# Moving the final residual add of the expert stage from the Vector engine to GpSimd, interleaved with the inverse-root service

A Trainium2 kernel in raw Bass, reviewed for correctness before it was run.

## The reference

~~~python
import numpy as np
import jax
import jax.numpy as jnp
def _softmax(x, axis=-1):
    return jax.nn.softmax(x, axis=axis)
def _gelu(x):
    return jax.nn.gelu(x, approximate=True)
def _silu(x):
    return jax.nn.silu(x)
def _sigmoid(x):
    return jax.nn.sigmoid(x)
def _layernorm(x, axis=-1, eps=1e-05):
    m = jnp.mean(x, axis=axis, keepdims=True)
    v = jnp.var(x, axis=axis, keepdims=True)
    return (x - m) / jnp.sqrt(v + eps)
def _scatter_add(tgt, idx, src, axis=0):
    return tgt.at[idx].add(src)
def _segment_sum(src, seg, n):
    return jax.ops.segment_sum(src, seg, n)
kernel_name = 'mk_sandwich_d2_jaxref_r4_1eff1b'
def setup_inputs(seed: int=0):
    np.random.seed(seed)
    _w = jnp.asarray
    def _L0_attn_setup():
        import math
        import jax, jax.numpy as jnp
        import numpy as np
        H = 16
        LAYER_POS = 12
        LAM_INIT = 0.8 - 0.6 * math.exp(-0.3 * (LAYER_POS - 1))
        LN_EPS = 1e-05
        def _heads(t, B, S, h, d):
            return t.reshape(B, S, h, d).transpose(0, 2, 1, 3)
        key = jax.random.key(seed)
        ks = jax.random.split(key, 12)
        B, S, E = (2, 512, 256)
        d = E // H
        w = 0.02
        return {'x': jax.random.normal(ks[0], (B, S, E), jnp.float32), 'Wq1': jax.random.normal(ks[1], (E, E), jnp.float32) * w, 'Wq2': jax.random.normal(ks[2], (E, E), jnp.float32) * w, 'Wk1': jax.random.normal(ks[3], (E, E), jnp.float32) * w, 'Wk2': jax.random.normal(ks[4], (E, E), jnp.float32) * w, 'Wv': jax.random.normal(ks[5], (E, 2 * E), jnp.float32) * w, 'Wo': jax.random.normal(ks[6], (2 * E, E), jnp.float32) * w, 'lq1': jax.random.normal(ks[7], (H, d), jnp.float32) * 0.1, 'lk1': jax.random.normal(ks[8], (H, d), jnp.float32) * 0.1, 'lq2': jax.random.normal(ks[9], (H, d), jnp.float32) * 0.1, 'lk2': jax.random.normal(ks[10], (H, d), jnp.float32) * 0.1}
    _L0_attn_in = _L0_attn_setup()
    def _L0_ffn_setup():
        import jax, jax.numpy as jnp
        import numpy as np
        EMB = 256
        FF = 4 * EMB
        def _ternary(w):
            scale = jnp.maximum(jnp.mean(jnp.abs(w)), 1e-08)
            w_t = jnp.clip(jnp.round(w / scale), -1.0, 1.0)
            return w + jax.lax.stop_gradient(w_t - w)
        key = jax.random.key(seed)
        kx, k1, k2, kb1, kb2 = jax.random.split(key, 5)
        x = jax.random.normal(kx, (4, 512, EMB), dtype=jnp.float32)
        lim1 = 1.0 / np.sqrt(EMB)
        lim2 = 1.0 / np.sqrt(FF)
        W1 = jax.random.uniform(k1, (FF, EMB), jnp.float32, -lim1, lim1)
        b1 = jax.random.uniform(kb1, (FF,), jnp.float32, -lim1, lim1)
        W2 = jax.random.uniform(k2, (EMB, FF), jnp.float32, -lim2, lim2)
        b2 = jax.random.uniform(kb2, (EMB,), jnp.float32, -lim2, lim2)
        return {'x': x, 'W1': W1, 'b1': b1, 'W2': W2, 'b2': b2}
    _L0_ffn_in = _L0_ffn_setup()
    def _L1_attn_setup():
        import jax, jax.numpy as jnp
        import numpy as np
        from jax import lax
        B, T, D = (8, 1024, 256)
        H, K = (16, 15)
        def _forward(inputs, W1, b1, W2, b2, conv_shared_weight):
            h = jnp.einsum('btd,de->bte', inputs, W1) + b1
            a, g = jnp.split(h, 2, axis=-1)
            x = a * jax.nn.sigmoid(g)
            w = jax.nn.softmax(conv_shared_weight, axis=-1)
            r = D // H
            filt = jnp.repeat(w.T.reshape(-1), r).reshape(K, D)
            filt = filt[:, None, :]
            conv = lax.conv_general_dilated(x, filt, window_strides=(1,), padding='SAME', dimension_numbers=('NHC', 'HIO', 'NHC'), feature_group_count=D)
            return jnp.einsum('btd,de->bte', conv, W2) + b2
        key = jax.random.key(seed)
        k0, k1, k2, k3 = jax.random.split(key, 4)
        scale1 = 1.0 / np.sqrt(D)
        return {'inputs': jax.random.normal(k0, (B, T, D), dtype=jnp.float32), 'W1': jax.random.normal(k1, (D, 2 * D), dtype=jnp.float32) * scale1, 'b1': jnp.zeros((2 * D,), dtype=jnp.float32), 'W2': jax.random.normal(k2, (D, D), dtype=jnp.float32) * scale1, 'b2': jnp.zeros((D,), dtype=jnp.float32), 'conv_shared_weight': jax.random.normal(k3, (H, K), dtype=jnp.float32)}
    _L1_attn_in = _L1_attn_setup()
    def _L1_ffn_setup():
        import jax, jax.numpy as jnp
        import numpy as np
        DIM = 256
        E = 16
        TOPK = 2
        G = 4
        TOPK_G = 2
        INTER = 128
        N_SHARED = 2
        ROUTE_SCALE = 1.0
        def _gate(xf, gate_w, gate_b):
            scores = xf @ gate_w.T
            scores = jax.nn.softmax(scores.astype(jnp.float32), axis=-1)
            orig = scores
            scores = scores + gate_b
            T = xf.shape[0]
            sg = scores.reshape(T, G, E // G)
            group_scores = jax.lax.top_k(sg, 2)[0].sum(-1)
            _, gidx = jax.lax.top_k(group_scores, TOPK_G)
            keep = jax.nn.one_hot(gidx, G).sum(axis=1) > 0
            sg = jnp.where(keep[:, :, None], sg, -jnp.inf)
            scores = sg.reshape(T, E)
            _, idx = jax.lax.top_k(scores, TOPK)
            weights = jnp.take_along_axis(orig, idx, axis=1)
            weights = (weights * ROUTE_SCALE).astype(xf.dtype)
            return (weights, idx)
        key = jax.random.key(seed)
        ks = jax.random.split(key, 16)
        s = lambda fan_in: 1.0 / np.sqrt(fan_in)
        inp = {'x': jax.random.normal(ks[0], (4, 256, DIM), dtype=jnp.float32), 'gate_w': jax.random.normal(ks[1], (E, DIM), dtype=jnp.float32) * s(DIM), 'gate_b': jnp.zeros((E,), dtype=jnp.float32), 'We1': jax.random.normal(ks[2], (E, DIM, INTER), dtype=jnp.float32) * s(DIM), 'be1': jnp.zeros((E, INTER), dtype=jnp.float32), 'We2': jax.random.normal(ks[3], (E, INTER, DIM), dtype=jnp.float32) * s(INTER), 'be2': jnp.zeros((E, DIM), dtype=jnp.float32), 'We3': jax.random.normal(ks[4], (E, DIM, INTER), dtype=jnp.float32) * s(DIM), 'be3': jnp.zeros((E, INTER), dtype=jnp.float32), 'ws1': jax.random.normal(ks[5], (DIM, N_SHARED * INTER), dtype=jnp.float32) * s(DIM), 'bs1': jnp.zeros((N_SHARED * INTER,), dtype=jnp.float32), 'ws2': jax.random.normal(ks[6], (N_SHARED * INTER, DIM), dtype=jnp.float32) * s(N_SHARED * INTER), 'bs2': jnp.zeros((DIM,), dtype=jnp.float32), 'ws3': jax.random.normal(ks[7], (DIM, N_SHARED * INTER), dtype=jnp.float32) * s(DIM), 'bs3': jnp.zeros((N_SHARED * INTER,), dtype=jnp.float32)}
        return inp
    _L1_ffn_in = _L1_ffn_setup()
    _d = {'L0_attn_x': _L0_attn_in['x'], 'L0_attn_Wq1': _L0_attn_in['Wq1'], 'L0_attn_Wq2': _L0_attn_in['Wq2'], 'L0_attn_Wk1': _L0_attn_in['Wk1'], 'L0_attn_Wk2': _L0_attn_in['Wk2'], 'L0_attn_Wv': _L0_attn_in['Wv'], 'L0_attn_Wo': _L0_attn_in['Wo'], 'L0_attn_lq1': _L0_attn_in['lq1'], 'L0_attn_lk1': _L0_attn_in['lk1'], 'L0_attn_lq2': _L0_attn_in['lq2'], 'L0_attn_lk2': _L0_attn_in['lk2'], 'L0_ffn_W1': _L0_ffn_in['W1'], 'L0_ffn_b1': _L0_ffn_in['b1'], 'L0_ffn_W2': _L0_ffn_in['W2'], 'L0_ffn_b2': _L0_ffn_in['b2'], 'L1_attn_W1': _L1_attn_in['W1'], 'L1_attn_b1': _L1_attn_in['b1'], 'L1_attn_W2': _L1_attn_in['W2'], 'L1_attn_b2': _L1_attn_in['b2'], 'L1_attn_conv_shared_weight': _L1_attn_in['conv_shared_weight'], 'L1_ffn_gate_w': _L1_ffn_in['gate_w'], 'L1_ffn_gate_b': _L1_ffn_in['gate_b'], 'L1_ffn_We1': _L1_ffn_in['We1'], 'L1_ffn_be1': _L1_ffn_in['be1'], 'L1_ffn_We2': _L1_ffn_in['We2'], 'L1_ffn_be2': _L1_ffn_in['be2'], 'L1_ffn_We3': _L1_ffn_in['We3'], 'L1_ffn_be3': _L1_ffn_in['be3'], 'L1_ffn_ws1': _L1_ffn_in['ws1'], 'L1_ffn_bs1': _L1_ffn_in['bs1'], 'L1_ffn_ws2': _L1_ffn_in['ws2'], 'L1_ffn_bs2': _L1_ffn_in['bs2'], 'L1_ffn_ws3': _L1_ffn_in['ws3'], 'L1_ffn_bs3': _L1_ffn_in['bs3']}
    _x0 = _d['L0_attn_x']
    _d['L0_attn_x'] = jax.random.normal(jax.random.fold_in(jax.random.key(seed), 1), (8, 1024, 256), dtype=_x0.dtype)
    del _x0
    return _d
def reference(L0_attn_x, L0_attn_Wq1, L0_attn_Wq2, L0_attn_Wk1, L0_attn_Wk2, L0_attn_Wv, L0_attn_Wo, L0_attn_lq1, L0_attn_lk1, L0_attn_lq2, L0_attn_lk2, L0_ffn_W1, L0_ffn_b1, L0_ffn_W2, L0_ffn_b2, L1_attn_W1, L1_attn_b1, L1_attn_W2, L1_attn_b2, L1_attn_conv_shared_weight, L1_ffn_gate_w, L1_ffn_gate_b, L1_ffn_We1, L1_ffn_be1, L1_ffn_We2, L1_ffn_be2, L1_ffn_We3, L1_ffn_be3, L1_ffn_ws1, L1_ffn_bs1, L1_ffn_ws2, L1_ffn_bs2, L1_ffn_ws3, L1_ffn_bs3):
    def _L0_attn_ref(x, Wq1, Wq2, Wk1, Wk2, Wv, Wo, lq1, lk1, lq2, lk2):
        import math
        import jax, jax.numpy as jnp
        import numpy as np
        H = 16
        LAYER_POS = 12
        LAM_INIT = 0.8 - 0.6 * math.exp(-0.3 * (LAYER_POS - 1))
        LN_EPS = 1e-05
        def _heads(t, B, S, h, d):
            return t.reshape(B, S, h, d).transpose(0, 2, 1, 3)
        B, S, E = x.shape
        d = E // H
        scale = 1.0 / math.sqrt(d)
        q1 = _heads(x @ Wq1, B, S, H, d)
        q2 = _heads(x @ Wq2, B, S, H, d)
        k1 = _heads(x @ Wk1, B, S, H, d)
        k2 = _heads(x @ Wk2, B, S, H, d)
        v = _heads(x @ Wv, B, S, H, 2 * d)
        causal = jnp.tril(jnp.ones((S, S), dtype=bool))
        neg_inf = jnp.float32(-jnp.inf)
        s1 = jnp.einsum('bhqd,bhkd->bhqk', q1, k1) * scale
        s2 = jnp.einsum('bhqd,bhkd->bhqk', q2, k2) * scale
        a1 = jax.nn.softmax(jnp.where(causal, s1, neg_inf), axis=-1)
        a2 = jax.nn.softmax(jnp.where(causal, s2, neg_inf), axis=-1)
        lam = jnp.exp(jnp.sum(lq1 * lk1, axis=-1)) - jnp.exp(jnp.sum(lq2 * lk2, axis=-1)) + LAM_INIT
        comb = a1 - lam[None, :, None, None] * a2
        out = jnp.einsum('bhqk,bhkv->bhqv', comb, v)
        mu = jnp.mean(out, axis=-1, keepdims=True)
        var = jnp.mean(jnp.square(out - mu), axis=-1, keepdims=True)
        normed = (out - mu) * jax.lax.rsqrt(var + LN_EPS)
        scaled = normed * (1.0 - LAM_INIT)
        merged = scaled.transpose(0, 2, 1, 3).reshape(B, S, 2 * E)
        return merged @ Wo
    def _L0_ffn_ref(x, W1, b1, W2, b2):
        import jax, jax.numpy as jnp
        import numpy as np
        EMB = 256
        FF = 4 * EMB
        def _ternary(w):
            scale = jnp.maximum(jnp.mean(jnp.abs(w)), 1e-08)
            w_t = jnp.clip(jnp.round(w / scale), -1.0, 1.0)
            return w + jax.lax.stop_gradient(w_t - w)
        h = jnp.einsum('bsd,fd->bsf', x, _ternary(W1)) + b1
        h = jax.nn.gelu(h, approximate=False)
        out = jnp.einsum('bsf,df->bsd', h, _ternary(W2)) + b2
        return out
    def _L1_attn_ref(inputs, W1, b1, W2, b2, conv_shared_weight):
        import jax, jax.numpy as jnp
        import numpy as np
        from jax import lax
        B, T, D = (8, 1024, 256)
        H, K = (16, 15)
        def _forward(inputs, W1, b1, W2, b2, conv_shared_weight):
            h = jnp.einsum('btd,de->bte', inputs, W1) + b1
            a, g = jnp.split(h, 2, axis=-1)
            x = a * jax.nn.sigmoid(g)
            w = jax.nn.softmax(conv_shared_weight, axis=-1)
            r = D // H
            filt = jnp.repeat(w.T.reshape(-1), r).reshape(K, D)
            filt = filt[:, None, :]
            conv = lax.conv_general_dilated(x, filt, window_strides=(1,), padding='SAME', dimension_numbers=('NHC', 'HIO', 'NHC'), feature_group_count=D)
            return jnp.einsum('btd,de->bte', conv, W2) + b2
        return _forward(inputs, W1, b1, W2, b2, conv_shared_weight)
    def _L1_ffn_ref(x, gate_w, gate_b, We1, be1, We2, be2, We3, be3, ws1, bs1, ws2, bs2, ws3, bs3):
        import jax, jax.numpy as jnp
        import numpy as np
        DIM = 256
        E = 16
        TOPK = 2
        G = 4
        TOPK_G = 2
        INTER = 128
        N_SHARED = 2
        ROUTE_SCALE = 1.0
        def _gate(xf, gate_w, gate_b):
            scores = xf @ gate_w.T
            scores = jax.nn.softmax(scores.astype(jnp.float32), axis=-1)
            orig = scores
            scores = scores + gate_b
            T = xf.shape[0]
            sg = scores.reshape(T, G, E // G)
            group_scores = jax.lax.top_k(sg, 2)[0].sum(-1)
            _, gidx = jax.lax.top_k(group_scores, TOPK_G)
            keep = jax.nn.one_hot(gidx, G).sum(axis=1) > 0
            sg = jnp.where(keep[:, :, None], sg, -jnp.inf)
            scores = sg.reshape(T, E)
            _, idx = jax.lax.top_k(scores, TOPK)
            weights = jnp.take_along_axis(orig, idx, axis=1)
            weights = (weights * ROUTE_SCALE).astype(xf.dtype)
            return (weights, idx)
        shape = x.shape
        xf = x.reshape(-1, DIM)
        weights, idx = _gate(xf, gate_w, gate_b)
        combine = (jax.nn.one_hot(idx, E, dtype=xf.dtype) * weights[..., None]).sum(1)
        h1 = jnp.einsum('td,edi->tei', xf, We1) + be1
        h3 = jnp.einsum('td,edi->tei', xf, We3) + be3
        h = jax.nn.silu(h1) * h3
        yo = jnp.einsum('tei,eid->ted', h, We2) + be2
        y = jnp.einsum('te,ted->td', combine, yo)
        z = jax.nn.silu(xf @ ws1 + bs1) * (xf @ ws3 + bs3) @ ws2 + bs2
        return (y + z).reshape(shape)
    x = L0_attn_x
    x = x + _layernorm(_L0_attn_ref(_layernorm(x, axis=-1), L0_attn_Wq1, L0_attn_Wq2, L0_attn_Wk1, L0_attn_Wk2, L0_attn_Wv, L0_attn_Wo, L0_attn_lq1, L0_attn_lk1, L0_attn_lq2, L0_attn_lk2), axis=-1)
    x = x + _layernorm(_L0_ffn_ref(_layernorm(x, axis=-1), L0_ffn_W1, L0_ffn_b1, L0_ffn_W2, L0_ffn_b2), axis=-1)
    x = x + _layernorm(_L1_attn_ref(_layernorm(x, axis=-1), L1_attn_W1, L1_attn_b1, L1_attn_W2, L1_attn_b2, L1_attn_conv_shared_weight), axis=-1)
    x = x + _layernorm(_L1_ffn_ref(_layernorm(x, axis=-1), L1_ffn_gate_w, L1_ffn_gate_b, L1_ffn_We1, L1_ffn_be1, L1_ffn_We2, L1_ffn_be2, L1_ffn_We3, L1_ffn_be3, L1_ffn_ws1, L1_ffn_bs1, L1_ffn_ws2, L1_ffn_bs2, L1_ffn_ws3, L1_ffn_bs3), axis=-1)
    return x
_drawn_inputs = setup_inputs
def setup_inputs(seed=0):
    import zlib
    import numpy as np
    out = dict(_drawn_inputs(seed))
    spreads = {'L1_attn_b1': (0.0, 0.1),
     'L1_attn_b2': (0.0, 0.1),
     'L1_ffn_gate_b': (0.0, 0.1),
     'L1_ffn_be1': (0.0, 0.648),
     'L1_ffn_be2': (0.0, 0.39),
     'L1_ffn_be3': (0.0, 0.676),
     'L1_ffn_bs1': (0.0, 0.1),
     'L1_ffn_bs2': (0.0, 0.1),
     'L1_ffn_bs3': (0.0, 0.1)}
    factors = {'L0_ffn_b1': 24.651, 'L0_ffn_b2': 64.0}
    for name, (base, spread) in spreads.items():
        noise = np.random.default_rng([zlib.crc32(name.encode()), seed]).standard_normal(out[name].shape)
        drawn = base * np.exp(spread * noise) if base else spread * noise
        out[name] = jnp.asarray(drawn.astype(out[name].dtype))
    for name, factor in factors.items():
        out[name] = (out[name] * factor).astype(out[name].dtype)
    return out
~~~

## The kernel before

This version passed the check below.

Parts that the change does not touch are left out, as marked.

~~~python
import math
from collections import namedtuple
from contextlib import ExitStack
import concourse.bass as bass
from concourse import mybir
F32, BF16, U32, F32R = mybir.dt.float32, mybir.dt.bfloat16, mybir.dt.uint32, mybir.dt.float32r
ALU, ACT, AX = mybir.AluOpType, mybir.ActivationFunctionType, mybir.AxisListType
P = 128
B, S, E = 8, 1024, 256
H, D = 16, 16
VD = 2 * D
VC = VD
VO = VD + 1
EC = E // P
GT = 4
GN = GT * P
G = B * S // GN
GB = S // GN
SB = S // P
MATS = 4
FF = 4 * E
FM = FF // P
K = 15
PAD = K // 2
CW = P - 2 * PAD
CNT = -(-S // CW)
ZL = 2 * P
NE, NG, INTER, NSH = 16, 4, 128, 2
NX = NE + NSH
EPG = NE // NG
TT = 2 * P
EPS = 1e-5
LAM_INIT = 0.8 - 0.6 * math.exp(-0.3 * (12 - 1))
MASKED = -1e30
BIG = 1e30
# ... lines 36 to 74 left out
class Mem:
    def __init__(self, nc, ctx, tag):
        self.nc, self.ctx, self.tag, self.own = nc, ctx, tag, []
    def sb(self, name, shape, dt=F32):
        return self.ctx.enter_context(self.nc.sbuf_tensor(f"{self.tag}_{name}", shape, dt))
    def ps(self, name, shape=(P, 512)):
        return self.ctx.enter_context(self.nc.psum_tensor(f"{self.tag}_{name}", list(shape), F32))
    def sem(self, name):
        self.own.append(self.nc.semaphore(f"{self.tag}_{name}").__enter__())
# ... lines 84 to 86 left out
def cleared(nc, *mems):
# ... lines 88 to 93 left out
    for one in own:
        nc.release_semaphore(one)
# ... lines 96 to 104 left out
def prepare(nc, ctx, I, C, total):
# ... lines 106 to 118 left out
    PARTS, THRESHOLDS, FILTERS = 3, 6, 24
# ... lines 120 to 240 left out
def project(nc, ctx, I, C, pre, tp, x_in, parts, values):
    NQ = MATS * EC
    NT = G * NQ
    STATS_AT, NORM_AT, TURN_AT, REST_AT = 0, 2, 4, 6
    SUM_AT, TERN_AT = 3, 5
# ... lines 246 to 248 left out
    xh, xl = m.sb("xh", [P, 2, EC, GN]), m.sb("xl", [P, 2, EC, GN])
    stats, mv, var, rstd = m.sb("stats", [P, GT, 6]), m.sb("mv", [P, GT, 2]), m.sb("var", [P, GT]), m.sb("rstd", [P, GT])
    pt = m.sb("pt", [P, NQ, 3, GN], BF16)
    rest = m.sb("rest", [P, 4, GN])
    vs = m.sb("vs", [P, 2, H, GT, VC])
    TQ = 4
    TW = EC * FF // TQ
# ... lines 256 to 296 left out
    def gpsimd(pool):
# ... lines 298 to 300 left out
        def rstd_of(g):
            pool.wait_ge(var_ready, g + 1)
            nc.gpsimd.tensor_tensor(rstd[:], var[:], C["neghalf"][:, 0:GT], ALU.pow).then_inc(rstd_ready, 1)
        def ternary(n, q):
            w, exact = (C[k][:].rearrange("p c n -> p (c n)")[:, q * TW:(q + 1) * TW] for k in (("w1t", "w1r"), ("w2t", "w2r"))[n])
# ... lines 306 to 321 left out
    def vector(v):
        st = Chain(v, stat, 2 * GT)
        def statistics(g):
            st.turn(g)
            v.wait_ge(x_loaded[g % 2], 16 * (g // 2 + 1))
            mean_var(v, st, C["go"], lambda t: x[:, g % 2, t], stats, mv, GT)
            v.tensor_scalar(var[:], mv[:, :, 1], EPS, None, ALU.add).then_inc(var_ready, 1)
        def norm(g):
            v.wait_ge(rstd_ready, g + 1)
            if g:
                v.wait_ge(tp_ready, g * EC)
            for t in range(GT):
                ins = v.tensor_scalar(xn[:, t], x[:, g % 2, t], mv[:, t, 0:1], rstd[:, t:t + 1], ALU.subtract, ALU.mult)
            ins.then_inc(xn_ready, 1)
        def x_rest(g):
# ... lines 337 to 460 left out
def attend(nc, keep, first, I, C, parts, values, heads):
    PARTS6 = [(0, 0), (0, 1), (1, 0), (1, 1), (0, 2), (2, 0)]
    KR = len(PARTS6) * D
    SL = 4
    T = B * H // 2
    HB = GN // P
    SCALE = 1.0 / math.sqrt(D)
    VR = VC - 1
    R, NB, NS = 6, 4, 3
    GROUPS = [(half, j, max(0, j - HB * half) * P) for half in (1, 0) for j in range(HB * (half + 1))]
    NGR = len(GROUPS)
    BLOCKS = [(a, mp) for a in range(2) for mp in range(2)]
    NST = NGR * len(BLOCKS)
    DIAG = [g for g, (half, j, off) in enumerate(GROUPS) if j >= HB * half]
    SUMS = [HB * 2, NGR]
# ... lines 476 to 480 left out
    ITEMS = [(a, item) for a in range(2) for item in items(a)]
    NI = len(ITEMS)
    NM = 4 * SB
    RING = [("max", n) for n in range(NI)]
    for before, step in ((2, ("rows", 0)), (3, ("turn", 1)), (27, ("turn", 0))):
        RING.insert(before, step)
    RING_AT = [23, 24, 27, 27, 29, 29, 29, 31, 32, 34, 34, 34, 34, 36, 37, 37, 39, 42, 42, 45, 46, 46, 48, 49,
               51, 51, 53, 54, 55, 55, 58, 59, 60, 61, 62, 63, 66, 66, 67, 67, 68]
    PV_AT = [9, 16, 21, 24, 30, 34, 36, 37, 40, 43, 50, 53]
    COPY_AT = [37, 54]
    SCALE_AT, PARTS_AT = 2, 3
# ... lines 492 to 495 left out
    RING_NO = {}
# ... lines 497 to 503 left out
    with ExitStack() as ctx:
# ... lines 505 to 528 left out
        LOADS = 16 * (2 * len(PARTS6) * 2 + 1)
        PLACED = 16 * 6
# ... lines 531 to 782 left out
class Power:
# ... lines 784 to 789 left out
    def ask(self, v, ins, k):
        self.request(ins)
        self.receive(v, k)
    def serve(self, nc, pool, var, rstd, k):
        pool.wait_ge(self.asked, self.before + k + 1)
        nc.gpsimd.tensor_tensor(rstd, var, self.C["neghalf"][:, 0:var.shape[1]], ALU.pow).then_inc(self.told, 1)
def power_order():
    order = ["a", "b", "a", "b"]
# ... lines 798 to 800 left out
def turn_order():
    HC = H * VD // P
# ... lines 803 to 810 left out
def merge_and_ffn(nc, ctx, early, I, C, heads, x_in, x_out, batch_stored):
    HC = H * VD // P
    NTP = HC + EC
# ... lines 814 to 818 left out
    hf, ht, hl = m.sb("hf", [P, FM, GN]), m.sb("ht", [P, FM, GN]), m.sb("hl", [P, FM, GN])
    yn, yb, yf, xo = m.sb("yn", [P, GT, E]), m.sb("yb", [P, GT, E]), m.sb("yf", [P, GT, E]), m.sb("xo", [P, 2, GT, E])
    stats, mv = m.sb("stats", [P, 3, GT, 6]), m.sb("mv", [P, 3, GT, 2])
    var, rstd, nmr = m.sb("var", [P, 3, GT]), m.sb("rstd", [P, 3, GT]), m.sb("nmr", [P, 3, GT])
    tp, hp, ya, yo = ([m.ps(f"{n}{i}") for i in range(2)] for n in ("tp", "hp", "ya", "yo"))
    h_loaded, x_loaded, x_stored = m.sems("h_loaded", 2), m.sems("x_loaded", 2), m.sems("x_stored", 2)
    (own_steps, tp_ready, tp_copied, ya_ready, ya_scale, ya_read, x1_ready, x1_scale, xn_ready,
     xl_ready, hid_ready, gelu_done, lo_ready, yo_ready, yo_read, y_scale, yf_ready, out_ready) = (m.sem(n) for n in (
        "own_steps", "tp_ready", "tp_copied", "ya_ready", "ya_scale", "ya_read", "x1_ready", "x1_scale",
        "xn_ready", "xl_ready", "hid_ready", "gelu_done", "lo_ready", "yo_ready", "yo_read", "y_scale", "yf_ready", "out_ready"))
    power = Power(C, 0)
    chunks, before, last = turn_order()
    def turned(g, c):
# ... lines 832 to 849 left out
    def sync(sp):
        def store(g):
            sp.wait_ge(out_ready, g + 1)
            sp.dma_start(at(og, g), xo[:, g % 2]).then_inc(x_stored[g % 2], 16)
        for g in range(G):
            if g + 4 < G:
# ... lines 856 to 863 left out
        for r in range(2):
            sp.wait_ge(x_stored[r], 16 * G // 2)
    def gpsimd(pool, first, end):
        for k, work in enumerate(power_order()):
            if first <= k < end:
                n = "abc".index(work)
                power.serve(nc, pool, var[:, n], rstd[:, n], k)
    def tensor(pe):
        pe.wait_ge(C["s_ffn"], 48)
# ... lines 873 to 940 left out
    def scalar(act):
# ... lines 942 to 948 left out
        def scaled(dst, src, n, t):
            return act.activation(dst, src, ACT.Identity, bias=nmr[:, n, t:t + 1], scale=rstd[:, n, t:t + 1])
        def norm_merged(g):
            act.wait_ge(ya_scale, g + 1)
            if g:
                act.wait_ge(x1_ready, g)
            for t in range(GT):
                scaled(yn[:, t], ya[t // 2][:, t % 2 * E:(t % 2 + 1) * E], 0, t).then_inc(ya_read, 1)
        def norm_x(g):
            act.wait_ge(x1_scale, g + 1)
# ... lines 959 to 963 left out
        def norm_out(g):
            act.wait_ge(y_scale, g + 1)
            if g:
                act.wait_ge(out_ready, g)
            for t in range(GT):
                ins = scaled(yf[:, t], yb[:, t], 2, t)
# ... lines 970 to 1000 left out
    def vector(v):
        own = Chain(v, own_steps)
        def spread(n, src):
            mean_var(v, own, C["go"], src, stats[:, n], mv[:, n], GT)
            power.request(v.tensor_scalar(var[:, n], mv[:, n, :, 1], EPS, None, ALU.add))
        def scales(n, k, ready):
            power.receive(v, k)
            v.scalar_tensor_tensor(out=nmr[:, n], in0=mv[:, n, :, 0], scalar=-1.0, in1=rstd[:, n], op0=ALU.mult, op1=ALU.mult).then_inc(ready, 1)
        def merged_stats(g):
            v.wait_ge(ya_ready, (g + 1) * GT)
            spread(0, lambda t: ya[t // 2][:, t % 2 * E:(t % 2 + 1) * E])
        def merged_add(g):
            v.wait_ge(ya_read, 4 * (g + 1))
            v.wait_ge(x_loaded[g % 2], 16 * (g // 2 + 1))
            if g >= 3:
                v.wait_ge(out_ready, g - 2)
            v.tensor_tensor(x1[:, g % 3], xs[:, g % 2], yn[:], ALU.add).then_inc(x1_ready, 1)
            v.wait_ge(x1_ready, g + 1)
            spread(1, lambda t: x1[:, g % 3, t])
# ... lines 1020 to 1026 left out
        def finish_stats(g):
# ... lines 1028 to 1034 left out
            spread(2, lambda t: yb[:, t])
        def finish(g):
            v.wait_ge(yf_ready, g + 1)
            if g >= 2:
                v.wait_ge(x_stored[g % 2], 16 * (g // 2))
            v.tensor_tensor(xo[:, g % 2], x1[:, g % 3], yf[:], ALU.add).then_inc(out_ready, 1)
        nth = {}
        for k, work in enumerate(power_order()):
# ... lines 1043 to 1051 left out
        for g in range(G):
# ... lines 1053 to 1065 left out
            if g:
                finish(g - 1)
            low_part(g, 7)
            if ahead:
# ... lines 1070 to 1074 left out
        scales(2, nth["c", G - 1], y_scale)
        finish(G - 1)
    return Stage(m, sync, gpsimd, tensor, scalar, vector, (load_first, load_next))
def project_attend_ffn(nc, I, C, parts, values, heads, x_in, x_out):
    FIRST = 2
# ... lines 1080 to 1155 left out
def convolve(nc, I, C, x_in, x_out):
    XC = CNT * CW + 2 * PAD
    XB = 4
    HC = P // D
    GROUPS = [(c, s) for c in range(EC) for s in ((0, 3), (3, 6), (6, HC))]
    NGR = len(GROUPS)
    TP = CNT // 3
    order, place, nth = conv_turns()
    with ExitStack() as ctx:
# ... lines 1165 to 1176 left out
        stats, mv = m.sb("stats", [P, 2, SB, 6]), m.sb("mv", [P, 2, SB, 2])
        var, rstd, nmr = m.sb("var", [P, 2, SB]), m.sb("rstd", [P, 2, SB]), m.sb("nmr", [P, 2, SB])
        tp, gp, cv, yo = ([m.ps(f"{n}{i}") for i in range(2)] for n in ("tp", "gp", "cv", "yo"))
        x_loaded, x_stored = m.sems("x_loaded", XB), m.sems("x_stored", XB)
        w1_loaded, band_loaded, w2_loaded = m.sem("w1_loaded"), m.sem("band_loaded"), m.sem("w2_loaded")
        (pads, w1_round, w1_rest, bias_steps, in_steps, out_steps, in_scale, out_scale, xn_ready, x_turned, xh_ready, xl_ready,
         gate_ready, sig_done, glu_done, cv_ready, cv_copied, c_turned, ct_ready, yo_ready, yo_read, yn_ready, out_ready) = (m.sem(n) for n in (
             "pads", "w1_round", "w1_rest", "bias_steps", "in_steps", "out_steps", "in_scale", "out_scale", "xn_ready", "x_turned", "xh_ready",
             "xl_ready", "gate_ready", "sig_done", "glu_done", "cv_ready", "cv_copied", "c_turned", "ct_ready", "yo_ready",
             "yo_read", "yn_ready", "out_ready"))
        NPAD = 2 * EC * 2 + 3
        requests = []
        for b in range(-2, B + 1):
            requests += [("out", b - 1)] * (b >= 1) + [("in", b + 2)] * (b + 2 < B)
        power = Power(C, 3 * G)
        xg = x_in.rearrange("(b t p) e -> b p t e", p=P, t=SB)
        og = x_out.rearrange("(b t p) e -> b p t e", p=P, t=SB)
# ... lines 1194 to 1196 left out
        def _(sp):
# ... lines 1198 to 1212 left out
            for b in range(B):
                sp.wait_ge(out_ready, 2 * b + 2)
                sp.dma_start(og[b], xs[:, b % XB]).then_inc(x_stored[b % XB], 16)
                if b + XB < B:
                    sp.wait_ge(x_stored[b % XB], 16 * (b // XB + 1))
                    load(b + XB)
            for r in range(XB):
                sp.wait_ge(x_stored[r], 16 * (B // XB))
        @block.gpsimd
        def _(pool):
            for k, (kind, b) in enumerate(requests):
                n = ("in", "out").index(kind)
                power.serve(nc, pool, var[:, n], rstd[:, n], k)
        @block.tensor
        def _(pe):
# ... lines 1228 to 1310 left out
        def _(act):
            def scaled(dst, src, n, t):
                return act.activation(dst, src, ACT.Identity, bias=nmr[:, n, t:t + 1], scale=rstd[:, n, t:t + 1])
            def norm_x(b, h):
                act.wait_ge(in_scale, b + 1)
# ... lines 1316 to 1347 left out
            def norm_out(b, h):
                act.wait_ge(out_scale, b + 1)
                for t in range(h * GT, (h + 1) * GT):
                    ins = scaled(yb[:, t], yb[:, t], 1, t)
                ins.then_inc(yn_ready, 1)
            for b in range(-2, B + 1):
                for n in range(CNT):
# ... lines 1355 to 1380 left out
        def _(v):
# ... lines 1382 to 1393 left out
            def spread(n, chain):
# ... lines 1395 to 1397 left out
                chain.wait()
                power.request(v.tensor_scalar(var[:, n], mv[:, n, :, 1], EPS, None, ALU.add))
            def scales(n, k, ready):
                power.receive(v, k)
                v.scalar_tensor_tensor(out=nmr[:, n], in0=mv[:, n, :, 0], scalar=-1.0, in1=rstd[:, n], op0=ALU.mult, op1=ALU.mult).then_inc(ready, 1)
            def rest_x(b, h, c):
                k = place["x", b, h, c]
# ... lines 1405 to 1413 left out
            def add_bias(b, n):
                v.wait_ge(yo_ready, b * SB + 2 * n + 2)
                if b and n == 0:
                    v.wait_ge(out_ready, 2 * b)
                v.tensor_tensor(yb[:, 2 * n:2 * n + 2], yo[n % 2][:].rearrange("p (t e) -> p t e", t=2),
                                bcast(cb2[:].unsqueeze(1), [P, 2, E]), ALU.add).then_inc(yo_read, 1)
            def finish(b, h):
                half = slice(h * GT, (h + 1) * GT)
                v.wait_ge(yn_ready, 2 * b + h + 1)
                ins = v.tensor_tensor(xs[:, b % XB, half], xs[:, b % XB, half], yb[:, half], ALU.add)
                ins.then_inc(out_ready, 1)
            for x in (xh, xl):
                for c in range(EC):
# ... lines 1427 to 1431 left out
            for b in range(-2, B + 1):
                for n in range(CNT):
# ... lines 1434 to 1458 left out
                    if b >= 1 and n in (6, 7):
                        finish(b - 1, n - 6)
                    if b + 2 < B and n in (6, 7):
                        rest_x(b + 2, 0, n - 6)
# ... lines 1463 to 1471 left out
def experts(nc, I, C, x_in, x_out):
    NT2 = (2 * B * S + NE * (TT - 1)) // TT
    REG = B * S + TT
    DUMP = NE * REG
    LEAST = 2 * B * S // TT
    NDUMP = NT2 - LEAST
    SPARE = DUMP - LEAST * TT
    TQ = TT // P
    XB = 4
    GW = E + XB
    RW = GW + 1
    XN, YB, XR = 4, 5, 7
    EVERY = NT2 // (XR + 1)
    W3, W2, BE2, BI = 2 * INTER, 4 * INTER, 4 * INTER + E, 4 * INTER + 2 * E
    rows = nc.dram_tensor("moe_rows", (DUMP + NDUMP * TT, RW), F32, kind="Internal").ap()
    outs = nc.dram_tensor("moe_outs", (2 * B * S + XB * TT, E), F32, kind="Internal").ap()
    with ExitStack() as ctx:
# ... lines 1489 to 1505 left out
        wx = second.take("r n", r=2, n=W2)
        xr = second.take("r t e", r=XR, t=GT, e=E)
        third = Cut(C["xw"][:].rearrange("p e n -> p (e n)"))
        yg, ya = third.take("r t k e", r=YB, t=GT, k=2, e=E), third.take("r t e", r=2, t=GT, e=E)
        yn, xo = third.take("t e", t=GT, e=E), third.take("r t e", r=2, t=GT, e=E)
        stats, mv, var, rstd = m.sb("stats", [P, GT, 6]), m.sb("mv", [P, GT, 2]), m.sb("var", [P, GT]), m.sb("rstd", [P, 2, GT])
        nmr = m.sb("nmr", [P, 2, GT])
        lg, ex, sc = m.sb("lg", [P, GT, NE]), m.sb("ex", [P, 2, GT, NE]), m.sb("sc", [P, GT, NE])
# ... lines 1514 to 1535 left out
        tx, hx, yx = bank[0:2], bank[2:4], bank[4:6]
        x_loaded, scattered, x_stored = m.sems("x_loaded", 2), m.sems("scattered", XN), m.sems("x_stored", 2)
        xg_loaded, yo_stored, y_loaded, x_back = m.sems("xg_loaded", XB), m.sems("yo_stored", XB), m.sems("y_loaded", YB), m.sems("x_back", XR)
        weights_kept, unweighted = m.sem("weights_kept"), m.sem("unweighted")
        (consts, own_steps, scale_ready, xn_ready, tp_ready, xt_ready, lg_ready, lg_shift, exp_done, weighed, sel_ready, cum_ready, slots_ready,
         h1_ready, h3_ready, silu_done, h_done, y_ready, sh_ready, zeros_stored, tab_ready, tabt_ready, rows_ready, w13_ready,
         xgt_ready, tx_ready, hx_ready, sx_done, gx_done, yx_ready, yo_ready, ids_set, ids_ready, yn_ready, out_ready) = (m.sem(n) for n in (
            "consts", "own_steps", "scale_ready", "xn_ready", "tp_ready", "xt_ready", "lg_ready", "lg_shift", "exp_done", "weighed", "sel_ready",
            "cum_ready", "slots_ready", "h1_ready", "h3_ready", "silu_done", "h_done", "y_ready", "sh_ready", "zeros_stored",
            "tab_ready", "tabt_ready", "rows_ready", "w13_ready", "xgt_ready", "tx_ready", "hx_ready", "sx_done", "gx_done",
            "yx_ready", "yo_ready", "ids_set", "ids_ready", "yn_ready", "out_ready"))
        power = Power(C, 3 * G + 2 * B)
        xw, sw = C["xw"], C["sw"]
        NC = 14
# ... lines 1550 to 1554 left out
        def _(sp):
# ... lines 1556 to 1580 left out
            for i in range(NT2):
                load_tile(i)
                if i % EVERY == EVERY - 1 and i // EVERY < XR:
                    sp.dma_start(xr[:, i // EVERY], at(xg_in, i // EVERY)).then_inc(x_back[i // EVERY], 16)
            for r in range(XB):
                sp.wait_ge(yo_stored[r], 16 * TQ * ((NT2 + XB - 1 - r) // XB))
            for g in range(YB):
                sp.dma_start(yg[:, g], at(yin, g)).then_inc(y_loaded[g], 16)
            for g in range(G):
                if g + YB < G:
                    sp.wait_ge(C["var_ready"], power.before + G + g + 1)
                    sp.dma_start(yg[:, g % YB], at(yin, g + YB)).then_inc(y_loaded[g % YB], 16)
                sp.wait_ge(out_ready, g + 1)
                if g + XR < G:
                    sp.dma_start(xr[:, g % XR], at(xg_in, g + XR)).then_inc(x_back[g % XR], 16)
                sp.dma_start(at(og, g), xo[:, g % 2]).then_inc(x_stored[g % 2], 16)
            for r in range(2):
                sp.wait_ge(x_stored[r], 16 * G // 2)
        @block.gpsimd
        def _(pool):
# ... lines 1601 to 1605 left out
            pool.memset(lower[:], 1.0).then_inc(consts, 1)
            pool.iota(rev[:], [[-1, NE]], base=NE, channel_multiplier=0, allow_small_or_imprecise_dtypes=True).then_inc(consts, 1)
            pool.iota(first_row[:], [[REG, NE]], base=0, channel_multiplier=0, allow_small_or_imprecise_dtypes=True).then_inc(consts, 1)
            pool.iota(steps[:], [[TT, B * S // TT]], base=0, channel_multiplier=0, allow_small_or_imprecise_dtypes=True).then_inc(consts, 1)
            pool.iota(tile_no[:], [[0, 1]], base=0, channel_multiplier=1, allow_small_or_imprecise_dtypes=True).then_inc(consts, 1)
            pool.iota(number[:], [[1, NE]], base=0, channel_multiplier=0, allow_small_or_imprecise_dtypes=True).then_inc(consts, 1)
            pool.iota(dump_row[:], [[TT, NT2]], base=SPARE, channel_multiplier=0, allow_small_or_imprecise_dtypes=True).then_inc(consts, 1)
            pool.wait_ge(consts, 12)
            pool.affine_select(out=upper[:], in_=upper[:], compare_op=ALU.is_gt, fill=0.0, base=0,
                               pattern=[[1, P]], channel_multiplier=-1).then_inc(consts, 1)
            pool.affine_select(out=lower[:], in_=lower[:], compare_op=ALU.is_ge, fill=0.0, base=0,
                               pattern=[[1, NE], [-1, NE]], channel_multiplier=0).then_inc(consts, 1)
            def send(g):
                if g >= XN:
                    pool.wait_ge(scattered[g % XN], 16 * 2 * GT * (g // XN))
                pool.iota(xn[:, g % XN, :, :, E:GW], [[1, 2], [2 * P, GT], [0, XB]], base=2 * g * GN, channel_multiplier=2,
                          allow_small_or_imprecise_dtypes=True).then_inc(ids_set, 1)
                pool.wait_ge(ids_set, g + 1)
                pool.wait_ge(xn_ready, 2 * g + 2)
                pool.wait_ge(slots_ready, g + 1)
                for t in range(GT):
                    for k in range(2):
                        n = k * GT + t
                        pool.indirect_dma_start(out=rows[:, :], out_offset=bass.IndirectOffsetOnAxis(ap=slot[:, g, n:n + 1], axis=0),
                                                in_=xn[:, g % XN, k, t], in_offset=None).then_inc(scattered[g % XN], 16)
            for g in range(2):
                power.serve(nc, pool, var[:], rstd[:, g], g)
            for g in range(G):
                if g + 2 < G:
                    power.serve(nc, pool, var[:], rstd[:, g % 2], g + 2)
                if g:
                    send(g - 1)
            send(G - 1)
            def ids(i):
                pool.wait_ge(xg_loaded[i % XB], 16 * (i // XB + 1))
                if i >= XB:
                    pool.wait_ge(yo_stored[i % XB], 16 * TQ * (i // XB))
                pool.tensor_copy(ident_u[:, i % XB], xg[:, i % XB, :, E + i % XB]).then_inc(ids_ready, 1)
            def send_back(i):
                pool.wait_ge(ids_ready, i + 1)
                pool.wait_ge(yo_ready, i + 1)
                for t in range(TQ):
                    pool.indirect_dma_start(out=outs[:, :], out_offset=bass.IndirectOffsetOnAxis(ap=ident_u[:, i % XB, t:t + 1], axis=0),
                                            in_=yo[:, i % XB, t], in_offset=None).then_inc(yo_stored[i % XB], 16)
            for i in range(2):
                ids(i)
            for i in range(NT2):
                if i + 2 < NT2:
                    ids(i + 2)
                send_back(i)
            for g in range(G):
                power.serve(nc, pool, var[:], rstd[:, g % 2], G + g)
        @block.tensor
        def _(pe):
            def transposes(g):
                pe.wait_ge(xn_ready, 2 * g + 1)
                pe.wait_ge(xt_ready, g * EC)
                if g >= 2:
                    pe.wait_ge(sh_ready, 2 * (g - 1))
                for c in range(EC):
                    for t in range(GT):
                        ins = nc.tensor.transpose(tp[c][:, t * P:(t + 1) * P], xn[:, g % XN, 0, t, c * P:(c + 1) * P], C["ident"][:])
                    ins.then_inc(tp_ready, 1)
            def logits(g):
                pe.wait_ge(xt_ready, (g + 1) * EC)
                if g:
                    pe.wait_ge(lg_shift, g)
                for t in range(GT):
                    for c in range(EC):
                        ins = nc.tensor.matmul(rt[:, t * NE:(t + 1) * NE], xt[:, g % 2, c, t * P:(t + 1) * P], C["gw"][:, c],
                                               start=(c == 0), stop=(c == EC - 1))
                ins.then_inc(lg_ready, 1)
            def hidden(g, x):
                if g:
                    pe.wait_ge(h_done, 2 * (g - 1) + x + 1)
                for n, (dst, ready) in enumerate(((h1, h1_ready), (h3, h3_ready))):
                    for c in range(EC):
                        ins = nc.tensor.matmul(dst[x][:], sw[:, x, n * W3 + c * P:n * W3 + (c + 1) * P], xt[:, g % 2, c],
                                               start=(c == 0), stop=(c == EC - 1))
                    ins.then_inc(ready, 1)
            def counts(g):
                pe.wait_ge(sel_ready, g + 1)
                if g:
                    pe.wait_ge(slots_ready, g)
                for t in range(GT + 1):
                    for k in range(min(t, GT - 1) + 1):
                        ins = nc.tensor.matmul(ct[:, t * NE:(t + 1) * NE], (upper if k == t else ones_b)[:], sel[:, k],
                                               start=(k == 0), stop=(k == min(t, GT - 1)))
                ins.then_inc(cum_ready, 1)
            def down(g):
                pe.wait_ge(h_done, 2 * g + 2)
                if g + 1 < G:
                    pe.wait_ge(xt_ready, (g + 2) * EC)
                for t in range(GT):
                    for x in range(2):
                        ins = nc.tensor.matmul(y[t // 2][:, t % 2 * E:(t % 2 + 1) * E], hh[:, x, t * P:(t + 1) * P], sw[:, x, W2:W2 + E],
                                               start=(x == 0), stop=(x == 1))
                    if t % 2:
                        ins.then_inc(y_ready, 1)
            pe.wait_ge(C["s_moe"], C["n_moe"])
            pe.wait_ge(consts, NC)
            transposes(0)
# ... lines 1708 to 1763 left out
        def _(act):
# ... lines 1765 to 1775 left out
            def normal(g):
# ... lines 1777 to 1779 left out
                for k in range(2):
                    for t in range(GT):
                        ins = act.activation(xn[:, g % XN, k, t, 0:E], xs[:, g % 2, t], ACT.Identity, bias=nmr[:, g % 2, t:t + 1],
                                             scale=rstd[:, g % 2, t:t + 1])
                    ins.then_inc(xn_ready, 1)
            act.wait_ge(x_loaded[0], 16)
# ... lines 1786 to 1827 left out
            for g in range(G):
                act.wait_ge(scale_ready, G + g + 1)
                if g:
                    act.wait_ge(out_ready, g)
                for t in range(GT):
                    ins = act.activation(yn[:, t], ya[:, g % 2, t], ACT.Identity, bias=nmr[:, g % 2, t:t + 1], scale=rstd[:, g % 2, t:t + 1])
                ins.then_inc(yn_ready, 1)
        @block.vector
        def _(v):
            own = Chain(v, own_steps)
            T3 = [P, GT, NE]
            def pre_stats(g):
# ... lines 1840 to 1842 left out
                mean_var(v, own, C["go"], lambda t: xs[:, g % 2, t], stats, mv, GT)
                power.request(v.tensor_scalar(var[:], mv[:, :, 1], EPS, None, ALU.add))
            def scales(k, r):
                power.receive(v, k)
                v.scalar_tensor_tensor(out=nmr[:, r], in0=mv[:, :, 0], scalar=-1.0, in1=rstd[:, r], op0=ALU.mult, op1=ALU.mult).then_inc(scale_ready, 1)
            def shift(g):
                v.wait_ge(lg_ready, g + 1)
# ... lines 1850 to 1950 left out
            v.tensor_reduce(tab[:, 0:1], starts[:], AX.X, ALU.add).then_inc(tab_ready, 1)
            v.tensor_reduce(tab[:, 1:2], part[:], AX.X, ALU.add).then_inc(tab_ready, 1)
            v.wait_ge(tabt_ready, 1)
            v.tensor_tensor(tab_i[:, 0], tp[0][0:1, 0:NT2], dump_row[:], ALU.add).then_inc(rows_ready, 1)
            v.tensor_copy(tab_i[:, 1], tp[0][0:1, P:P + NT2]).then_inc(rows_ready, 1)
            def expert(i):
                return bass.ds(v.value_load(tab_i[0:1, 1, i:i + 1], min_val=0, max_val=NE - 1), 1)
            def part_of(one, a, b):
                return xw[:, one, a:b].rearrange("p x n -> p (x n)")
            def gated(i, one):
                v.wait_ge(hx_ready, i + 1)
                v.wait_ge(sx_done, i + 1)
                if i >= 2:
                    v.wait_ge(yx_ready, i - 1)
                v.scalar_tensor_tensor(out=hg[:, i % 2], in0=hx[i % 2][:, TT:2 * TT], scalar=part_of(one, BI + 1, BI + 2), in1=sg[:, i % 2],
                                       op0=ALU.add, op1=ALU.mult).then_inc(gx_done, 1)
            def keep_weights(i):
                v.wait_ge(xg_loaded[i % XB], 16 * (i // XB + 1))
                if i >= XB:
                    v.wait_ge(yo_ready, i - XB + 1)
                v.tensor_copy(gate_w[:, i % XB], xg[:, i % XB, :, GW]).then_inc(weights_kept, 1)
            def biased(i, one):
                v.wait_ge(yx_ready, i + 1)
                if i >= XB:
                    v.wait_ge(yo_stored[i % XB], 16 * TQ * (i // XB))
                v.tensor_tensor(yo[:, i % XB], yx[i % 2][:].rearrange("p (t e) -> p t e", t=TQ),
                                bcast(part_of(one, BE2, BE2 + E).unsqueeze(1), [P, TQ, E]), ALU.add).then_inc(unweighted, 1)
                v.wait_ge(unweighted, i + 1)
                v.wait_ge(weights_kept, i + 1)
                v.tensor_tensor(yo[:, i % XB], yo[:, i % XB], bcast(gate_w[:, i % XB].unsqueeze(2), [P, TQ, E]), ALU.mult).then_inc(yo_ready, 1)
            v.wait_ge(rows_ready, 5)
            for r in range(XN):
                v.wait_ge(scattered[r], 16 * 2 * GT * G // XN)
            before = None
            for i in range(NT2):
                one = expert(i)
                gated(i, one)
                keep_weights(i)
                if i:
                    biased(i - 1, before)
                before = one
            biased(NT2 - 1, before)
            def combine(g):
                r = g % 2
                v.wait_ge(y_loaded[g % YB], 16 * (g // YB + 1))
                for k in range(2):
                    own.link(v.tensor_tensor(ya[:, r], yg[:, g % YB, :, k], ya[:, r] if k else sh[:, g], ALU.add))
            def out_var(g):
                mean_var(v, own, C["go"], lambda t: ya[:, g % 2, t], stats, mv, GT)
                power.request(v.tensor_scalar(var[:], mv[:, :, 1], EPS, None, ALU.add))
            def finish(g):
                v.wait_ge(yn_ready, g + 1)
                v.wait_ge(x_back[g % XR], 16 * (g // XR + 1))
                if g >= 2:
                    v.wait_ge(x_stored[g % 2], 16 * (g // 2))
                v.tensor_tensor(xo[:, g % 2], xr[:, g % XR], yn[:], ALU.add).then_inc(out_ready, 1)
            combine(0)
            out_var(0)
            for g in range(G):
                if g + 1 < G:
                    combine(g + 1)
                scales(G + g, g % 2)
                if g + 1 < G:
                    out_var(g + 1)
                finish(g)
def program(nc, I, out):
    with ExitStack() as ctx:
        m = Mem(nc, ctx, "c")
        C = {
            "neglam": m.sb("neglam", [P, B * H]),
            "ident": m.sb("ident", [P, P]), "fold": m.sb("fold", [P, 2 * VO]),
            "thr": m.sb("thr", [P, 2, 2]), "identb": m.sb("identb", [P, P], BF16), "mask": m.sb("mask", [P, P], BF16),
            "tri_g": m.sb("tri_g", [P, NG, NG]), "neghalf": m.sb("neghalf", [P, H * GT]),
            "s_qkv": m.sem("s_qkv"), "s_ffn": m.sem("s_ffn"), "s_band": m.sem("s_band"), "s_moe": m.sem("s_moe"), "go": m.sem("go"),
            "var_ready": m.sem("var_ready"), "rstd_ready": m.sem("rstd_ready"),
            "sw": m.sb("sw", [P, NSH, 2 * EC * INTER + E]),
            "xb1": m.sb("xb1", [P, NX]), "xb3": m.sb("xb3", [P, NX]), "bs2": m.sb("bs2", [P, E]),
            "gw": m.sb("gw", [P, EC, NE]), "gb": m.sb("gb", [P, GT, NE]),
        }
        parts = nc.dram_tensor("parts", (3, MATS, B * E, S), BF16, kind="Internal").ap()
        values = nc.dram_tensor("values", (B * H, P, SB * VC), F32, kind="Internal").ap()
        heads = nc.dram_tensor("heads", (B * GB, P, GT * H * VD), F32, kind="Internal").ap()
        z_rows = nc.dram_tensor("z_rows", (P * (H * ZL + 1) + ZL,), F32, kind="Internal").ap()
        C["spread"] = z_rows[0:P * (H * ZL + 1)].rearrange("(p n) -> p n", p=P)[:, 0:H * ZL]
        C["bands"] = z_rows[P - 1:P - 1 + P * H * ZL].rearrange("(p h l) -> p h l", p=P, h=H)[:, :, 0:CW]
        x2 = nc.dram_tensor("x2", (B * S, E), F32, kind="Internal").ap()
        x3 = nc.dram_tensor("x3", (B * S, E), F32, kind="Internal").ap()
        with ExitStack() as until_ffn:
            ffn = Mem(nc, until_ffn, "f")
            C["wo"], C["b1"], C["b2"] = ffn.sb("wo", [P, H * VD // P, E]), ffn.sb("b1", [P, FM]), ffn.sb("b2", [P, E])
            C["w1r"], C["w2r"] = ffn.sb("w1r", [P, EC, FF]), ffn.sb("w2r", [P, FM, E])
            project_attend_ffn(nc, I, C, parts, values, heads, I["x"], x2)
        C["xw"] = m.sb("xw", [P, NE, 2 * EC * INTER + 2 * E + 2])
        convolve(nc, I, C, x2, x3)
        experts(nc, I, C, x3, out)
def layouts(a):
    import numpy as np
    c = np.ascontiguousarray
    by = lambda v, n: c(v.reshape(n, P).T)
    fold = np.zeros((2, 2, VC, 2, VO), np.float32)
    for mp in range(2):
        for n in range(VC - 1):
            fold[:, mp, n, mp, n] = 1
            fold[:, mp, n, mp, VD - 1] = -1
        fold[:, mp, VC - 1, mp, VD] = 1
    return {
        "fold": fold.reshape(P, 2 * VO),
        "x": c(a["L0_attn_x"].reshape(B * S, E)),
        "wqk": np.stack([a["L0_attn_Wq1"], a["L0_attn_Wq2"], a["L0_attn_Wk1"], a["L0_attn_Wk2"]]),
        "Wv": a["L0_attn_Wv"], "Wo": a["L0_attn_Wo"],
        "lq1": a["L0_attn_lq1"], "lk1": a["L0_attn_lk1"], "lq2": a["L0_attn_lq2"], "lk2": a["L0_attn_lk2"],
        "w1t": c(a["L0_ffn_W1"].T), "b1": by(a["L0_ffn_b1"], FM), "w2t": c(a["L0_ffn_W2"].T), "b2": a["L0_ffn_b2"],
        "cw1": a["L1_attn_W1"], "cb1": by(a["L1_attn_b1"], 2 * EC), "cw2": a["L1_attn_W2"], "cb2": a["L1_attn_b2"],
        "cw": a["L1_attn_conv_shared_weight"],
        "gw": c(a["L1_ffn_gate_w"].T), "gb": a["L1_ffn_gate_b"],
# ... lines 2066 to 2071 left out
def kernel(**inputs):
# ... lines 2073 to 2077 left out
    for name, a in layouts({k: np.asarray(v) for k, v in inputs.items()}).items():
        arrays[f"in_{name}"] = np.ascontiguousarray(a)
        aps[name] = nc.dram_tensor(f"in_{name}", a.shape, mybir.dt.from_np(a.dtype), kind="ExternalInput").ap()
    out = nc.dram_tensor("out_x", (B * S, E), F32, kind="ExternalOutput").ap()
# ... lines 2082 to 2085 left out
~~~

## The change

The closing loop of `experts` normalises the combined expert output and adds the residual. The change takes the residual add `finish(g)` off the Vector engine, which is busy with `combine` and `out_var`, and gives it to GpSimd, which had only the small `pow` calls there. GpSimd serves the power request of group g+1 before it finishes group g, so the statistics of the next group are not held up by the add. Vector can then run ahead on combines and statistics while ScalarE normalises and GpSimd adds.

~~~diff
--- before.py
+++ after.py
@@ -1652,10 +1652,19 @@
             for i in range(NT2):
                 if i + 2 < NT2:
                     ids(i + 2)
                 send_back(i)
+            def finish(g):
+                pool.wait_ge(yn_ready, g + 1)
+                pool.wait_ge(x_back[g % XR], 16 * (g // XR + 1))
+                if g >= 2:
+                    pool.wait_ge(x_stored[g % 2], 16 * (g // 2))
+                pool.tensor_tensor(xo[:, g % 2], xr[:, g % XR], yn[:], ALU.add).then_inc(out_ready, 1)
+            power.serve(nc, pool, var[:], rstd[:, 0], G)
             for g in range(G):
-                power.serve(nc, pool, var[:], rstd[:, g % 2], G + g)
+                if g + 1 < G:
+                    power.serve(nc, pool, var[:], rstd[:, (g + 1) % 2], G + g + 1)
+                finish(g)
         @block.tensor
         def _(pe):
             def transposes(g):
                 pe.wait_ge(xn_ready, 2 * g + 1)
@@ -1997,23 +2006,16 @@
                     own.link(v.tensor_tensor(ya[:, r], yg[:, g % YB, :, k], ya[:, r] if k else sh[:, g], ALU.add))
             def out_var(g):
                 mean_var(v, own, C["go"], lambda t: ya[:, g % 2, t], stats, mv, GT)
                 power.request(v.tensor_scalar(var[:], mv[:, :, 1], EPS, None, ALU.add))
-            def finish(g):
-                v.wait_ge(yn_ready, g + 1)
-                v.wait_ge(x_back[g % XR], 16 * (g // XR + 1))
-                if g >= 2:
-                    v.wait_ge(x_stored[g % 2], 16 * (g // 2))
-                v.tensor_tensor(xo[:, g % 2], xr[:, g % XR], yn[:], ALU.add).then_inc(out_ready, 1)
             combine(0)
             out_var(0)
             for g in range(G):
                 if g + 1 < G:
                     combine(g + 1)
                 scales(G + g, g % 2)
                 if g + 1 < G:
                     out_var(g + 1)
-                finish(g)
 def program(nc, I, out):
     with ExitStack() as ctx:
         m = Mem(nc, ctx, "c")
         C = {
~~~

## The check

The check is the build for the chip, then a run in the instruction-level simulator with its race detector on. The run must end, and the outputs must be finite and agree with the reference within bounds. The ways it can end:

A. it passes
B. a data race: two accesses to the same memory (SBUF, PSUM or DRAM) that nothing orders, a PSUM bank conflict among them
C. a semaphore race: a wait that different increments can meet, or an increment or clear that is not ordered with a wait and can change what the wait sees
D. deadlock or hang: instructions wait on each other for ever, whether the build finds the cycle, the simulator stops, or the run times out
E. NaN or inf turns up in an output or on the way
F. wrong values: finite, but they differ from the reference by more than the check allows
G. a read of memory that was never written or still holds another tile's data, or an access out of bounds
H. the build refuses the kernel: no space, an operand or instruction that the hardware rules do not allow, or a check of the builder such as low-precision accumulation
I. the chip stops the program with an error

## The review, before the run

Moving `finish` also moves its waits. Vector used to stop once per trip on `v.wait_ge(yn_ready, g + 1)`, and anything that relied on that stop needs another order now.

**`ya`, two slots: the doubtful place.** Vector writes `ya[:, g % 2]` in `combine(g)`. ScalarE reads it in `act.activation(yn[:, t], ya[:, g % 2, t], ...)` once `scale_ready` reaches G+g+1. In trip g, Vector runs `combine(g + 1)`, which overwrites the slot that the normalisation of group g-1 reads.
- Before: `finish(g - 1)` in the previous trip waited for `yn_ready >= g`, so that normalisation was complete.
- After: `combine` waits only on `y_loaded[g % YB]`, and its `own.link` is Vector's own chain.
- The last thing Vector received from GpSimd is answer G+g-1. GpSimd gave it in its trip g-2, after `finish(g - 3)`, which proves only `yn_ready >= g-2`. Two more are needed.
- `y_loaded` is no help. Load g+1 is issued in the sync trip g-4, which follows `out_ready >= g-4`; the first five loads have no such wait.

Smallest case: in trip 0 Vector runs `combine(1)`, `scales(G, 0)` and `out_var(1)`. In trip 1 it runs `combine(2)`, which writes `ya[:, 0]`. ScalarE starts reading `ya[:, 0]` only when `scales(G, 0)` increments `scale_ready`. Between that increment and the overwrite, Vector does only `out_var(1)` on the other slot.

By the Trainium skill's "ScalarE: Activation LUTs" figures, four activations of 256 columns with two pointer operands take about 2 µs. `out_var` is of the same order, so timing gives no protection. The pattern repeats for every group from 2 on. `mean_var` and `Chain` are not shown, but `C["go"]` is shared with other stages and is unlikely to count this stage's normalisations.

**`nmr` and `rstd`, two slots.** `scales(G + g)` writes `nmr[:, g % 2]` after answer G+g. GpSimd gives that answer after `finish(g - 2)`, hence after `yn_ready >= g-1`, so ScalarE is done with the slot. `serve` writes `rstd` after the same wait. Safe.

**`var`, `mv`, `stats`.** `out_var(g + 1)` follows `scales(G + g)`, whose `receive` shows that GpSimd has read `var`. Unchanged and safe.

**`yn`.** ScalarE waits `out_ready >= g` before rewriting it; GpSimd increments that when the add completes. Safe.

**`xo`.** GpSimd waits `x_stored[g % 2]` at 16*(g//2), and sync stores after `out_ready >= g+1`. Safe.

**`xr`.** GpSimd waits `x_back`; sync reloads the slot after `out_ready`. Safe.

**`yg`.** Sync reloads after `var_ready` reaches `power.before + G + g + 1`, which Vector raises after `combine(g)`. Safe.

**Aliasing with expert weights.** `yg` is loaded only after all `yo_stored` waits, and `ya`, `yn` and `xo` follow from it. Safe.

**Counts and deadlock.** GpSimd serves G, then G+1 to G+G-1 one per trip, so G answers meet G requests. Request G+g+1 comes after answer G+g, already given in the previous GpSimd trip. `finish(g)` needs `scale_ready` G+g+1, which needs answer G+g and, through `combine(g + 1)`, load g+1, which waits for earlier groups. `out_ready` has one producer and G increments. No cycle is visible.

**Legality and numerics.** The operands are SBUF fp32 of equal shape, so GpSimd may add them; no PSUM is touched. The arithmetic is the same add.

The least trusted place is `combine(g + 1)` overwriting `ya` without any wait on `yn_ready`. If the detector did not catch it, wrong values could follow.

A 4%, B 91%, C 1%, D 1%, E 0.5%, F 2%, G 0.25%, H 0.25%, I 0%.
Forecast: B.

## The result

The version failed with a data race.

~~~text
RaceCondition: Single-core race (core 0)
WRITE(c_xw) without proper synchronization with prior op READ(c_xw) which is Activation instruction #4891, but this WRITE is only synchronized with Activation instructions through #4890.
Prior Instruction I-87421 : ACT Activation wait:S[moe_scale_ready]>=17 out=[dt.float32@c_xw_set+12288:[[16416, 128], [1, 256]]] in=[dt.float32@c_xw_set+10240:[[16416, 128], [1, 256]], dt.float32@moe_nmr_set:[[8, 128], [1, 1]], dt.float32@moe_rstd_set:[[8, 128], [1, 1]], 0] func=ActivationFunctionType.Identity 
Current Instruction I-91958 : DVE TensorTensor wait:S[moe_y_loaded2]>=16 out=[dt.float32@c_xw_set+10240:[[16416, 128], [1, 1024]]] in=[dt.float32@c_xw_set+4096:[[16416, 128], [512, 4], [1, 256]], dt.float32@moe_sh_set+2048:[[16384, 128], [1, 1024]]] op=AluOpType.add  update:S[moe_own_steps]++1
~~~

## The repair

A later version passed the same check. Against the failing version:

~~~diff
--- before.py
+++ after.py
@@ -1996,18 +1996,20 @@
                 gated(i, one)
                 keep_weights(i)
                 if i:
                     biased(i - 1, before)
                 before = one
             biased(NT2 - 1, before)
             def combine(g):
                 r = g % 2
                 v.wait_ge(y_loaded[g % YB], 16 * (g // YB + 1))
+                if g >= 2:
+                    v.wait_ge(yn_ready, g - 1)
                 for k in range(2):
                     own.link(v.tensor_tensor(ya[:, r], yg[:, g % YB, :, k], ya[:, r] if k else sh[:, g], ALU.add))
             def out_var(g):
                 mean_var(v, own, C["go"], lambda t: ya[:, g % 2, t], stats, mv, GT)
                 power.request(v.tensor_scalar(var[:], mv[:, :, 1], EPS, None, ALU.add))
             combine(0)
             out_var(0)
             for g in range(G):
                 if g + 1 < G:
~~~

## Why

**The fault.** `ya` has two slots. Vector fills slot `g % 2` in `combine(g)` with `own.link(v.tensor_tensor(ya[:, r], ...))`. ScalarE reads that slot in `act.activation(yn[:, t], ya[:, g % 2, t], ...)`. A slot may be refilled only after ScalarE has normalised the group it held, and `yn_ready` is the count that reports this.

Before the change, `combine` needed no wait of its own. Vector's `finish(g)` ended each trip with `v.wait_ge(yn_ready, g + 1)`. When trip g called `combine(g + 1)`, Vector had already seen `yn_ready >= g`, so group g-1 was done with the slot. The change moved `finish`, with that wait, to GpSimd. Nothing on Vector replaced it.

**The tool's message, by numbers.** G is 8·1024/512 = 16. In `third`, `yg` takes 5·4·2·256 = 10240 elements, `ya` starts at 10240, and its two slots of 1024 end at 12288, where `yn` starts.
- The prior instruction reads 256 columns at 10240 and writes 12288, after `moe_scale_ready >= 17`. That wait is G+g+1 with g = 0, so this is the normalisation of group 0, t = 0, reading `ya[:, 0, 0]`.
- The current instruction writes 1024 columns at 10240. It reads `c_xw` at 4096, which is `yg[:, 2]` with k = 0 (2·2048), and `sh` at 2048, which is `sh[:, 2]`. It waits on `moe_y_loaded2`. It is the first add of `combine(2)`, called in Vector's trip 1.

Vector's order is `combine(0)`, `out_var(0)`, then trip 0: `combine(1)`, `scales(G, 0)`, `out_var(1)`, then trip 1: `combine(2)`. `scales(G, 0)` releases the ScalarE read, and nothing after it waits for that read. The only answer Vector has received for this loop is G, which GpSimd serves before its loop and so before any `finish`. The detector therefore finds Vector synchronised with Activation only through #4890, one short of the reading instruction.

The gap recurs at every later group. In trip g the last answer received, G+g-1, proves at most `yn_ready >= g-2`, and g is needed.

**The repair.** Both added lines belong to the cure:
- `if g >= 2:` exempts the first use of each slot, which has no earlier reader in this loop.
- `v.wait_ge(yn_ready, g - 1)` is exact. The slot's previous group is g-2, and its normalisation raises `yn_ready` to g-1. `ins.then_inc(yn_ready, 1)` sits on the last of the four activations, so all four reads are covered. The wait precedes both adds of the k loop.

In trip g this asks for `yn_ready >= g`, the value the old `finish(g - 1)` asked for. It restores a real order and does not merely quiet the checker.

It adds no cycle. Group g-1's normalisation needs `scale_ready` G+g, raised in Vector's trip g-1, ahead of the new wait. It also needs `out_ready >= g-1` from GpSimd's `finish(g - 2)`. In GpSimd's order that follows the serve of G+g-1, whose request Vector made in trip g-2. The repaired version passed the whole check with the add still on GpSimd.

**Not settled.** The message is an ordering finding. It does not show that any value came out wrong in that run, nor which instruction #4890 is. Whether the repaired version is faster than the original is not shown.

## On a chip

Yes, it could do harm: ScalarE could normalise a later group's sums with an earlier group's scale, which gives finite wrong outputs. The Trainium skill's overview says engines run in parallel and synchronise only through semaphores, and in the code, from g = 2 on, ScalarE's group g-1 also waits for GpSimd's `finish(g - 2)`, which comes after the answer that lets Vector go on to `combine(g + 1)`. Whether the overlap occurs depends on timing; not run on a chip.

## The review in hindsight

The forecast was right, and the place was right: `combine(2)` overwriting `ya[:, 0]` with nothing to order it after the normalisation of group 0. The deciding step was to ask what had relied on Vector's once-per-trip stop at `yn_ready`, and then to compute what the remaining answer proves: `yn_ready >= g-2` where g is needed.

One step was weaker than it looked. The claim that `out_var` takes about as long as the four activations had no figure behind it, since `mean_var` is not printed. The argument did not need it.

For trips from 2 on, the printed code gives a better reason. GpSimd serves answer G+g-1 before `finish(g - 2)`, while ScalarE's group g-1 waits for `out_ready` from that same `finish`. Vector may thus reach the overwrite before ScalarE has even started reading.

## What to carry to other kernels

When work moves from one engine to another, list every wait that moves with it and ask what else on the old engine was ordered only because it came after that wait. For each buffer the old engine still writes, find the wait that proves the slot's last reader is done, and check its count over the trips. With n slots and a count that the reader raises from zero, once per group when its reads are complete, writing group g (from g = n on) needs that count at g-n+1; an answer that another engine gives without having waited for that read does not supply it.
